# A change to a kernel

A Trainium2 kernel in raw Bass. Each change is traced through the code before it is run; then its result is given, and at the end why.

## The inputs

The reference program's inputs, by name, type and shape:

~~~text
x: float32 [10000, 128]
adj: float32 [10000, 10000]
L0_gnn_item_feat: float32 [10000, 128]
L0_gnn_W_item: float32 [128, 128]
L0_gnn_b_item: float32 [128]
L0_gnn_W_user: float32 [128, 128]
L0_gnn_b_user: float32 [128]
L1_gnn_W: float32 [128, 128]
L1_gnn_a: float32 [256, 1]
~~~

## The kernel

This version passes the check below. Parts that the changes do not touch are left out, as marked.

~~~python
from contextlib import ExitStack
import concourse.bass as bass
from concourse import mybir
ALU = mybir.AluOpType
ACT = mybir.ActivationFunctionType
F32 = mybir.dt.float32
U8 = mybir.dt.uint8
U32 = mybir.dt.uint32
AX_X = mybir.AxisListType.X
P = 128
D = 128
Q = 32
A = P // Q
IB = 512
TPB = IB // P
SB = 2 * IB
SPC = 8
LN_EPS = 1e-5
SLOPE = 0.2
F_CAP = 75.0
EMPTY = 1e-18
LOWEST = -3.0e38
def resnorm_two_graph_layers(nc, x, adj, item, w_item, b_item, w_user, b_user, w_att, a_att, out):
    N = x.shape[0]
    NB = N // IB
    TAIL = N - NB * IB
    TG = -(-TAIL // Q)
    TW = TG * Q
    STEPS = -(-N // P)
    WIN = STEPS * Q
    BASE = [0, WIN, 2 * WIN, N - WIN]
    DUP = 3 * WIN - BASE[3]
    NC = -(-STEPS // SPC)
    LS = STEPS - (NC - 1) * SPC
    NP = NB * IB + IB
    HC = NC // 2
    RAW = 5
    HG = IB // Q // 2
    PW = 2 * SPC * Q
    UPB = NC
    HALVES = 2 * NC
    NK = (NB + 1) // 2
    KW = IB + TAIL
    TZ = D + 2
    OD = D + 1
    SG = 4
    SGROUPS = -(-STEPS // SG)
    S1 = 64
    SPLIT = STEPS - 2 * SPC
    ITEM_GROUPS = [(0,), (1,), (2,)] + [(c, c + 1) for c in range(3, NC - 1, 2)] + [(NC - 1,)]
    WB = IB // 4
    assert NC % 2 == 0 and NB % 2 == 1 and UPB % RAW == 0 and 0 < DUP < P and TG > HG and NK == NC
    assert TAIL == 2 * P + 16 and S1 % SG == 0 and BASE[3] + S1 * Q <= NB * IB and BASE[3] + Q * Q <= (NB - 2) * IB
    def steps_of(c):
        return SPC if c < NC - 1 else LS
    with ExitStack() as ctx:
        def sb(name, shape, dt=F32):
            return ctx.enter_context(nc.sbuf_tensor(name, shape, dt))
        def sem(name):
            return ctx.enter_context(nc.semaphore(name))
        mask_dram = nc.dram_tensor("mask_scratch", [NB + 1, P, NC * WB], U32, kind="Internal").ap()
        x1_dram = nc.dram_tensor("x1_scratch", [NP, D], F32, kind="Internal").ap()
        t_dram = nc.dram_tensor("t_scratch", [1, NP], F32, kind="Internal").ap()
        s_dram = nc.dram_tensor("s_scratch", [1, NP], F32, kind="Internal").ap()
# ... lines 65 to 89 left out
        x_in = area_s[:, 0, :]
# ... lines 91 to 97 left out
        ident = z_right[:, 0:P]
        ones = sb("ones", [P, P])
        drop_last = sb("drop_last", [P, P])
        w_in = sb("w_in", [P, 3, D])
        w_t = sb("w_t", [P, 3, D])
# ... lines 103 to 111 left out
        empty_sums = sb("empty_sums", [P, 1])
        ts_col = sb("ts_col", [P, 2, TPB])
        ts_row = sb("ts_row", [2 * TPB, P])
        t_max = sb("t_max", [P, NB + 2])
        t_part = sb("t_part", [P, 1])
        t_top = sb("t_top", [1, 1])
        shift = sb("shift", [P, 4])
        t_blocks = sb("t_blocks", [P, 3 * Q])
        t_cols = sb("t_cols", [P, 3 * Q])
        a_col = sb("a_col", [P, STEPS])
        ab_col = sb("ab_col", [P, STEPS])
        c_col = sb("c_col", [P, STEPS])
        den_inv = sb("den_inv", [P, 2 * TPB])
        stats = sb("stats", [P, 2 * TPB, 6])
        mv = sb("mv", [P, 2 * TPB, 2])
        std_o = sb("std_o", [P, 2 * TPB])
        rstd_o = sb("rstd_o", [P, 2 * TPB])
        mean_r = sb("mean_r", [P, 2 * TPB])
        banks = [ctx.enter_context(nc.psum_tensor(f"bank{i}", [P, IB], F32)) for i in range(8)]
        acc1 = banks[0:2]
        ps_z, ps_tst = banks[3:5], banks[5]
        item_banks = (banks[4:6], banks[2:4])
        h_banks = (banks[0:2], banks[6:8])
        ps_setup = banks[6:8]
        acc2 = (banks[0:2], banks[2:4])
        ps_out = banks[4:7]
        ps_top = banks[7]
        weights_loaded = sem("weights_loaded")
        constants_made = sem("constants_made")
        weights_turned = sem("weights_turned")
        weights_turned_sb = sem("weights_turned_sb")
        wa_product = sem("wa_product")
        wa_sb = sem("wa_sb")
        setup_products = sem("setup_products")
        z_right_made = sem("z_right_made")
        item_loaded = [sem(f"item_loaded{i}") for i in range(len(ITEM_GROUPS))]
# ... lines 148 to 156 left out
        h_product = sem("h_product")
        h_ready = sem("h_ready")
        h_cleared = sem("h_cleared")
        adj_loaded = [sem(f"adj_loaded{i}") for i in range(RAW)]
        half_turned = sem("half_turned")
# ... lines 162 to 167 left out
        x_loaded = sem("x_loaded")
        x_turned = sem("x_turned")
# ... lines 170 to 230 left out
        block = ctx.enter_context(nc.Block())
        def blocks(eng, body):
            body(0, 0, IB, True)
            body(1, 1, IB, False)
            body(2, 0, IB, False)
            with eng.Fori(3, NB - 1, 2) as k:
                body(k, 1, IB, False)
                body(k + 1, 0, IB, False)
            body(NB, 1, TW, False)
        def super_blocks(eng, body):
            body(0, 0, SB, True)
            body(1, 1, SB, False)
            with eng.Fori(1, NK // 2 - 1) as half:
                body(2 * half, 0, SB, False)
                body(2 * half + 1, 1, SB, False)
            body(NK - 2, 0, SB, False)
            body(NK - 1, 1, KW, False)
        def is_first(k):
            return isinstance(k, int) and k == 0
        def tiles_of(width):
            return [(t, min(P, width - t * P)) for t in range(-(-width // P))]
        PARTS = [(0, IB // P), (IB // P, len(tiles_of(KW)))]
        def last_rows(n):
            return min(P, KW - n * P)
        def last_sums_at(t):
            return (ps_out[t // 2], (t % 2) * OD) if t < PARTS[0][1] else (ps_out[2], (t - PARTS[1][0]) * OD)
        def prob_of(k, b):
            late = isinstance(k, int) and k == NK - 1 and b >= SPLIT + SPC
            return prob_late[:, b - SPLIT - SPC, :] if late else prob[:, b % SPC, :]
        def load_adjacency(eng, k, u, width, quarters):
            pair, half, slot = u // 2, u % 2, u % RAW
            cols = PW if pair < HC - 1 else (SPC + LS) * Q
            if u >= RAW:
                v = u - RAW
                eng.wait_ge(half_turned, k * HALVES + 4 * (v // 2) + v % 2 + 3)
            elif not is_first(k):
                v = u + UPB - RAW
                eng.wait_ge(half_turned, (k - 1) * HALVES + 4 * (v // 2) + v % 2 + 3)
            for a in quarters:
                lo = BASE[a] + pair * PW
                if half == 0 or width == IB:
                    src = adj[bass.ds(k * IB + half * HG * Q, HG * Q), lo:lo + cols].rearrange("(g i) w -> i g w", i=Q)
                    dst = raw[a * Q:(a + 1) * Q, slot, :, 0:cols]
                else:
                    rows = TAIL - HG * Q
                    src = adj[N - rows:N, lo:lo + cols]
                    dst = raw[a * Q:a * Q + rows, slot, 0, 0:cols]
                eng.dma_start(dst, src).then_inc(adj_loaded[slot], 16)
        def load_items(eng, group, quarters):
            chunks = ITEM_GROUPS[group]
            n = steps_of(chunks[0])
            for a in quarters:
                lo = BASE[a] + chunks[0] * SPC * Q
                rows = item[lo:lo + len(chunks) * n * Q, :]
                home = h[a * Q:(a + 1) * Q, chunks[0] * SPC:chunks[0] * SPC + len(chunks) * n, :]
                if n == SPC:
                    rows = rows.rearrange("(c j s) d -> j c (s d)", c=len(chunks), j=Q)
                    home = home.rearrange("p (c s) d -> p c (s d)", c=len(chunks))
                else:
                    rows = rows.rearrange("(s j) d -> j s d", j=Q)
                eng.dma_start(home, rows).then_inc(item_loaded[group], 16)
        @block.sync
        def _(sp):
            sp.dma_start(w_in[:, 0, :], w_item).then_inc(w_item_loaded, 16)
            load_items(sp, 0, (0, 1))
            sp.dma_start(vectors[:, 0:D], b_item.rearrange("(a d) -> a d", a=1)).then_inc(vectors_loaded, 16)
            sp.dma_start(vectors[:, D:3 * D], a_att.rearrange("d a -> a d")).then_inc(vectors_loaded, 16)
            sp.dma_start(vectors[:, 3 * D:4 * D], b_user.rearrange("(a d) -> a d", a=1)).then_inc(vectors_loaded, 16)
            for group in range(1, len(ITEM_GROUPS)):
                load_items(sp, group, (0, 1))
            for u in range(RAW):
                load_adjacency(sp, 0, u, IB, (0, 1))
            sp.dma_start(w_in[:, 1, :], w_user).then_inc(weights_loaded, 16)
            sp.dma_start(x_in, x[0:IB, :].rearrange("(p t) d -> p (t d)", t=TPB)).then_inc(x_loaded, 16)
            def load_x(k, width):
                sp.wait_ge(x_turned, k)
                blocks_in = x_in.rearrange("p (b f) -> p b f", f=Q)
                for a in range(A):
                    cols = slice(a * Q, (a + 1) * Q)
                    if width == IB:
                        src = x[bass.ds(k * IB, IB), cols].rearrange("(b i) f -> i b f", i=Q)
                        sp.dma_start(blocks_in[a * Q:(a + 1) * Q, :, :], src).then_inc(x_loaded, 16)
                    else:
                        full = TAIL // Q
                        src = x[NB * IB:NB * IB + full * Q, cols].rearrange("(b i) f -> i b f", i=Q)
                        sp.dma_start(blocks_in[a * Q:(a + 1) * Q, 0:full, :], src).then_inc(x_loaded, 16)
                        rest = TAIL - full * Q
                        sp.dma_start(blocks_in[a * Q:a * Q + rest, full, :], x[N - rest:N, cols]).then_inc(x_loaded, 16)
            def block_loads(k, par, width, first):
                for u in range(UPB):
                    if first and u < RAW:
                        continue
                    if u == 0:
                        load_x(k, width)
                    load_adjacency(sp, k, u, width, (0, 1))
            blocks(sp, block_loads)
            def load_mask(k, par):
                for half in range(2):
                    src = mask_dram[bass.ds(2 * k + half, 1), :, :].rearrange("o p (c w) -> (o p) c w", w=WB)
                    sp.dma_start(packed_in[:, par, :, half * WB:(half + 1) * WB], src).then_inc(mask_loaded[par], 16)
            def load_x1(k):
                if not is_first(k):
                    sp.wait_ge(residual2_added, k)
                sp.dma_start(x1_in.rearrange("p (t d) -> p t d", d=D),
                             x1_dram[bass.ds(k * SB, SB), :].rearrange("(t p) d -> p t d", p=P)).then_inc(x1_loaded, 16)
            def load_t(part):
                for lo in ((0,) if part == 0 else (Q, 2 * Q)):
                    n = min(STEPS, lo + Q) - lo
                    for a in range(A):
                        src = t_dram[:, BASE[a] + lo * Q:BASE[a] + (lo + n) * Q].rearrange("o (s j) -> (o s) j", j=Q)
                        sp.dma_start(t_blocks[a * Q:a * Q + n, lo:lo + Q], src).then_inc(t_loaded[part], 16)
            def load_right(part):
                lo, hi = ((0, S1 // 2), (S1 // 2, S1), (S1, STEPS))[part]
                for a in range(A):
                    rows = x1_dram[BASE[a] + lo * Q:BASE[a] + hi * Q, :]
                    sp.dma_start(awh[a * Q:(a + 1) * Q, lo:hi, :], rows.rearrange("(s j) d -> j s d", j=Q)).then_inc(awh_loaded[part], 16)
            last = NB * HALVES
            sp.wait_ge(h_ready, NC)
            for half in range(2):
                sp.wait_ge(masks_stored[half], 16 * 4)
# ... lines 351 to 354 left out
            sp.wait_ge(x1_stored_dram, 16 * NB)
            sp.wait_ge(half_turned, last + 2 * 6)
            load_right(0)
            sp.wait_ge(half_turned, last + 2 * 8)
            load_right(1)
            sp.wait_ge(chunk_contracted, NC * (NB + 1))
# ... lines 361 to 364 left out
            load_right(2)
            sp.wait_ge(half_turned, last + HALVES)
            sp.wait_ge(s_stored_dram, 16 * (NB + 1))
            sp.dma_start(f_row[:, SB:NP], s_dram[:, SB:NP].to_broadcast([P, NP - SB])).then_inc(s_loaded[1], 16)
            for half in range(2):
                sp.wait_ge(masks_stored[half], 16 * (NB + 1))
            def layer2(k, par, width, first):
                if not (isinstance(k, int) and k >= NK - 1):
                    if not (isinstance(k, int) and k >= NK - 2):
                        sp.wait_ge(mask_unpacked, (k + 1) * NC)
                        load_mask(k + 2, par)
                    load_x1(k + 1)
# ... lines 377 to 382 left out
            sp.wait_ge(last_rows_dve, 3)
            sp.dma_start(out[lo + IB + 2 * P:N, :], o_out[0:TAIL - 2 * P, IB // P + 2, :]).then_inc(rows_stored, 16)
        @block.gpsimd
        def _(pool):
            nc.gpsimd.memset(ones[:, :], 1.0).then_inc(constants_made, 1)
            nc.gpsimd.memset(ident, 0.0).then_inc(constants_made, 1)
            pool.wait_ge(constants_made, 2)
            nc.gpsimd.affine_select(out=ident, in_=ident, compare_op=ALU.not_equal, fill=1.0, base=0,
                                    pattern=[[-1, P]], channel_multiplier=1).then_inc(constants_made, 1)
            for n in range(SPC):
                bit = 1 << (SPC - 1 - n)
                nc.gpsimd.memset(bit_of.bitcast(U8)[:, 4 * n:4 * n + 4], bit)
                last = nc.gpsimd.memset(bit_inv[:, n:STEPS:SPC], 1.0 / bit)
            last.then_inc(constants_made, 1)
            nc.gpsimd.memset(eps_col[:, :], LN_EPS)
            nc.gpsimd.memset(x1_acc[:, :], 0.0)
            nc.gpsimd.memset(t_blocks[:, :], 0.0)
            nc.gpsimd.memset(t_max[:, :], LOWEST).then_inc(constants_made, 1)
            pool.wait_ge(constants_made, 4)
            nc.gpsimd.affine_select(out=drop_last[:, :], in_=ident, compare_op=ALU.not_equal, fill=-1.0, base=1 - P,
                                    pattern=[[0, P]], channel_multiplier=1).then_inc(constants_made, 1)
            pool.wait_ge(constants_made, 6)
            nc.gpsimd.affine_select(out=drop_last[:, :], in_=drop_last[:, :], compare_op=ALU.not_equal, fill=0.0, base=2 - 2 * P,
                                    pattern=[[1, P]], channel_multiplier=1).then_inc(constants_made, 1)
            whole = DUP // Q
            pool.wait_ge(constants_made, 7)
            nc.gpsimd.memset(bit_inv[3 * Q:P, 0:whole], 0.0).then_inc(constants_made, 1)
            pool.wait_ge(constants_made, 8)
            nc.gpsimd.memset(bit_inv[3 * Q:3 * Q + DUP % Q, whole:whole + 1], 0.0).then_inc(constants_made, 1)
            pool.wait_ge(constants_made, 9)
            pool.wait_ge(h_ready, 1)
            nc.gpsimd.memset(h[3 * Q:P, 0:whole, :], 0.0).then_inc(h_cleared, 1)
            pool.wait_ge(h_cleared, 1)
            nc.gpsimd.memset(h[3 * Q:3 * Q + DUP % Q, whole:whole + 1, :], 0.0).then_inc(h_cleared, 1)
        @block.tensor
        def _(pe):
            def item_transposes(c):
                for group, chunks in enumerate(ITEM_GROUPS):
                    if c == chunks[0]:
                        pe.wait_ge(item_loaded[group], 16 * A)
                if c >= 2:
                    pe.wait_ge(item_turned_sb, c - 1)
                order = ident.rearrange("p (a g j) -> p g a j", a=A, j=Q // SPC) if steps_of(c) == SPC else ident
                for s in range(steps_of(c)):
                    to = item_banks[c % 2][s // 4][:, (s % 4) * P:(s % 4 + 1) * P]
                    mm = nc.tensor.transpose(to, h[:, c * SPC + s, :], order)
                mm.then_inc(item_turned, 1)
            def h_products(c):
                n = steps_of(c)
                pe.wait_ge(item_turned_sb, c + 1)
                if c >= 2:
                    pe.wait_ge(h_ready, c - 1)
                for s in range(n):
                    mm = nc.tensor.matmul(h_banks[c % 2][s // 4][:, (s % 4) * D:(s % 4 + 1) * D],
                                          item_t[:, c % 2, s * P:(s + 1) * P], w_t[:, 0, :], start=True, stop=True)
                mm.then_inc(h_product, 1)
            def keep_busy(bank, n):
                for _ in range(n):
                    nc.tensor.matmul(bank[:, 0:P], ones[:, :], ones[:, :], start=True, stop=True)
            pe.wait_ge(constants_made, 1)
            for a in range(A):
                rows = slice(a * Q, (a + 1) * Q)
                nc.tensor.matmul((banks[0], banks[1], banks[3], banks[6])[a][:, 0:2 * P], ones[rows, :],
                                 ones[rows, None, :].to_broadcast([Q, 2, P]), start=True, stop=True, tile_position=(a * Q, 0))
            keep_busy(banks[1], 6)
            pe.wait_ge(constants_made, 3)
            pe.wait_ge(w_item_loaded, 16)
            nc.tensor.transpose(ps_setup[0][:, 0:D], w_in[:, 0, :], ident).then_inc(w_item_turned, 1)
            item_transposes(0)
            item_transposes(1)
            pe.wait_ge(vectors_loaded, 48)
            nc.tensor.matmul(ps_setup[1][:, 0:D], ones[0:1, :], vectors[0:1, 0:D], start=True, stop=True)
            for n, lo in enumerate((2 * D, D, 3 * D)):
                mm = nc.tensor.matmul(ps_setup[1][:, D + n:D + n + 1], vectors[0:1, lo:lo + D], ones[0:1, 0:1], start=True, stop=True)
            mm.then_inc(vectors_spread, 1)
            pe.wait_ge(w_item_turned_sb, 1)
            for c in range(NC):
                if 1 <= c < NC - 1:
                    item_transposes(c + 1)
                if c == 1:
                    pe.wait_ge(vectors_sb, 1)
                h_products(c)
            def weight_products(c):
                if c == 4:
                    pe.wait_ge(weights_loaded, 16 * 2)
                    for n in (1, 2):
                        mm = nc.tensor.transpose(banks[3 + n][:, 0:D], w_in[:, n, :], ident)
                    mm.then_inc(weights_turned, 1)
                if c == 5:
                    pe.wait_ge(x_loaded, 16)
                    for t in range(TPB):
                        mm = nc.tensor.transpose(banks[2][:, t * P:(t + 1) * P], x_in[:, t * D:(t + 1) * D], ident)
                    mm.then_inc(first_x_turned, 1)
                if c == 6:
                    pe.wait_ge(weights_turned_sb, 1)
                    nc.tensor.matmul(banks[3][:, 0:2], w_t[:, 2, :], a_cols[:, :], start=True, stop=True).then_inc(wa_product, 1)
                if c == 7:
                    pe.wait_ge(wa_sb, 1)
                    nc.tensor.matmul(ps_setup[0][:, 0:2], ones[:, :], w_ts[:, :], start=True, stop=True)
                    pe.wait_ge(constants_made, 7)
                    nc.tensor.matmul(ps_setup[1][:, 0:D], drop_last[:, :], w_in[:, 2, :], start=True, stop=True).then_inc(setup_products, 1)
            def z_rows(k, width):
                pe.wait_ge(residual_added, k + 1)
                if is_first(k):
                    pe.wait_ge(z_right_made, 1)
                else:
                    pe.wait_ge(x1_rows_ready, k)
                for t, m in tiles_of(width):
                    mm = nc.tensor.matmul(ps_z[t // 2][0:m, (t % 2) * TZ:(t % 2 + 1) * TZ], yz[:, t * P:t * P + m], z_right[:, :],
                                          start=True, stop=True)
                mm.then_inc(z_rows_ready, 1)
            def scores_back(k):
                pe.wait_ge(scores_made, k + 1)
                if not is_first(k):
                    pe.wait_ge(scores_sb, k)
                nc.tensor.transpose(ps_tst[0:2 * TPB, 0:P], ts_col[:, :, :].rearrange("p o t -> p (o t)"), ident).then_inc(scores_turned, 1)
            def contract(k, par, width, first):
                live = width if width == IB else TAIL
                for c in range(NC):
                    if first:
                        pe.wait_ge(h_ready, c + 1)
                        if c == 0:
                            pe.wait_ge(h_cleared, 2)
                    pe.wait_ge(half_turned, k * HALVES + 2 * c + 2)
                    if c == 0 and not (isinstance(k, int) and k < 2):
                        pe.wait_ge(relu_done, k - 1)
                    if c == (8 if first else 4):
                        pe.wait_ge(x_turned, k + 1)
                        if first:
                            pe.wait_ge(weights_turned_sb, 1)
                        nc.tensor.matmul(acc1[par][:, 0:live], w_t[:, 1, :], x_t[:, 0:live], start=False, stop=False)
                    for s in range(steps_of(c)):
                        mm = nc.tensor.matmul(acc1[par][:, 0:live], h[:, c * SPC + s, :],
                                              adj_t[:, c % 2, s * width:s * width + live],
                                              start=(c == 0 and s == 0), stop=(c == NC - 1 and s == LS - 1))
                    mm.then_inc(chunk_contracted, 1)
                    if first:
                        weight_products(c)
                    else:
                        if c == 2:
                            z_rows(k - 1, IB)
                        if c == 7:
                            scores_back(k - 1)
            blocks(pe, contract)
            keep_busy(ps_out[2], 4)
            z_rows(NB, TAIL)
            keep_busy(ps_out[2], 10)
            pe.wait_ge(top_partial, 1)
            nc.tensor.transpose(ps_top[0:1, 0:P], t_part[:, :], ident).then_inc(top_turned, 1)
            pe.wait_ge(top_found, 1)
            nc.tensor.matmul(ps_top[:, P:P + 1], ones[0:1, :], t_top[0:1, 0:1], start=True, stop=True).then_inc(top_broadcast, 1)
            scores_back(NB)
            keep_busy(ps_out[2], 15)
            def out_products(k, width):
                pe.wait_ge(sums_sb, 2 * (k + 1))
                if not is_first(k):
                    pe.wait_ge(exp_done, k)
                for t, m in tiles_of(width):
                    mm = nc.tensor.matmul(ps_out[t // 3][0:m, (t % 3) * OD:(t % 3 + 1) * OD], sums[:, t * P:t * P + m], w_fin[:, :],
                                          start=True, stop=True)
                mm.then_inc(out_product, 1)
            def layer2(k, par, width, first):
                if not (isinstance(k, int) and k < 2):
                    pe.wait_ge(sums_sb, 2 * (k - 1))
                for b in range(STEPS):
# ... lines 548 to 560 left out
                    if first and b == 40:
                        pe.wait_ge(x1_summed, NB + 1)
                        for t in range(TPB):
                            mm = nc.tensor.matmul(ps_top[:, 0:1], x1_acc[:, t * P:(t + 1) * P], ones[:, 0:1],
                                                  start=t == 0, stop=t == TPB - 1)
                        mm.then_inc(x1_sum_product, 1)
            super_blocks(pe, layer2)
            def last_products(part):
                pe.wait_ge(sums_sb, 2 * (NK - 1) + part + 1)
                for t in range(*PARTS[part]):
                    bank, at = last_sums_at(t)
                    mm = nc.tensor.matmul(bank[:, at:at + OD], sums[:, t * P:(t + 1) * P], w_fin[:, :], start=True, stop=True)
                mm.then_inc(last_product, 1)
            for b in range(SPLIT, STEPS):
                right = nc.tensor.matmul(acc2[1][1][:, 0:TAIL], awh[:, b, :], prob_of(NK - 1, b)[:, IB:KW], start=False, stop=b == STEPS - 1)
# ... lines 576 to 581 left out
        def _(dve):
            dve.wait_ge(w_item_turned, 1)
            nc.vector.tensor_copy(w_t[:, 0, :], ps_setup[0][:, 0:D]).then_inc(w_item_turned_sb, 1)
            dve.wait_ge(vectors_spread, 1)
            nc.vector.tensor_copy(a_cols[:, :], ps_setup[1][:, D:D + 2])
# ... lines 587 to 589 left out
            def half_transposed(k, c, half, width):
                u = 2 * (c // 2) + half
                steps = steps_of(c)
                groups = HG if half == 0 or width == IB else TG - HG
                if c % 2 == 0:
                    dve.wait_ge(adj_loaded[u % RAW], (k * (UPB // RAW) + u // RAW + 1) * (16 * A))
                if half == 0 and not (is_first(k) and c < 2):
                    dve.wait_ge(chunk_contracted, k * NC + c - 1)
                    dve.wait_ge(mask_made, k * NC + c - 1)
                dst = adj_t[:, c % 2, 0:steps * width].rearrange("p (s g i) -> p s g i", s=steps, i=Q)[:, :, half * HG:half * HG + groups, :]
                src = raw[:, u % RAW, 0:groups, (c % 2) * SPC * Q:((c % 2) * SPC + steps) * Q].rearrange("p g (s i) -> p s g i", i=Q)
                nc.vector.transpose(dst, src).then_inc(half_turned, 1)
            def residual(k, width):
                dve.wait_ge(relu_done, k + 1)
                nc.vector.tensor_tensor(yz[:, 0:width], yz[:, 0:width], x_t[:, 0:width], ALU.add).then_inc(residual_added, 1)
            def x_transposed(k, width):
                if is_first(k):
                    dve.wait_ge(first_x_turned, 1)
                    nc.vector.tensor_copy(x_t.rearrange("p (i t) -> p i t", t=TPB),
                                      banks[2][:, :].rearrange("p (t i) -> p i t", t=TPB)).then_inc(x_turned, 1)
                    return
                dve.wait_ge(x_loaded, (1 if width == IB else 5) * 16 + 64 * k)
                dve.wait_ge(residual_added, k)
                nc.vector.transpose(x_t[:, 0:width], x_in[:, 0:width]).then_inc(x_turned, 1)
            def z_of(t):
                return ps_z[t // 2], (t % 2) * TZ
            def row_stats1(k, width):
                dve.wait_ge(z_rows_ready, k + 1)
                tiles = tiles_of(width)
                for t, m in tiles:
                    bank, at = z_of(t)
                    last = nc.vector.bn_stats(stats[0:m, t, :], bank[0:m, at:at + D])
                last.then_inc(norm1_stats, 1)
                dve.wait_ge(norm1_stats, k + 1)
                nc.vector.nop(nofuse=True)
                for t, m in tiles:
                    last = nc.vector.bn_aggr(mv[0:m, t, :], stats[0:m, t, :])
                last.then_inc(norm1_moments, 1)
            def scores(k, width):
                nt = len(tiles_of(width))
# ... lines 630 to 634 left out
                for q in range(-(-nt // 2)):
                    m = min(2, nt - 2 * q)
                    last = nc.vector.tensor_tensor(ts_col[:, :, 2 * q:2 * q + m].rearrange("p o t -> p t o"),
                                                   ps_z[q][:, 0:m * TZ].rearrange("p (t d) -> p t d", d=TZ)[:, :, D:TZ],
                                                   rstd_o[:, 2 * q:2 * q + m, None].to_broadcast([P, m, 2]), ALU.mult)
                last.then_inc(scores_made, 1)
                dve.wait_ge(scores_made, k + 1)
                if width == IB:
                    nc.vector.reduce_max(t_max[:, bass.ds(k, 1)], ts_col[:, 0, :], AX_X).then_inc(t_max_taken, 1)
                else:
                    nc.vector.reduce_max(t_max[:, NB:NB + 1], ts_col[:, 0, 0:2], AX_X)
                    nc.vector.tensor_copy(t_max[0:TAIL - 2 * P, NB + 1:NB + 2], ts_col[0:TAIL - 2 * P, 0, 2:3]).then_inc(t_max_taken, 1)
            def normed(k, width):
                if not is_first(k):
                    dve.wait_ge(x1_stored_dram, 16 * k)
                    dve.wait_ge(x1_summed, k)
                for t, m in tiles_of(width):
                    bank, at = z_of(t)
                    last = nc.vector.tensor_scalar(x1_rows[0:m, t, :], bank[0:m, at:at + D], mv[0:m, t, 0:1],
                                                   rstd_o[0:m, t:t + 1], ALU.subtract, ALU.mult)
                last.then_inc(x1_rows_ready, 1)
            def summed(k, width):
                dve.wait_ge(x1_rows_ready, k + 1)
                if width == IB:
                    nc.vector.tensor_tensor(x1_acc[:, :], x1_acc[:, :], x1_rows.rearrange("p t d -> p (t d)"), ALU.add).then_inc(x1_summed, 1)
                else:
                    dve.wait_ge(x1_summed, k)
                    nc.vector.tensor_tensor(x1_acc[:, 0:2 * D], x1_acc[:, 0:2 * D], x1_rows[:, 0:2, :].rearrange("p t d -> p (t d)"), ALU.add)
                    live = TAIL - 2 * P
                    nc.vector.tensor_tensor(x1_acc[0:live, 2 * D:3 * D], x1_acc[0:live, 2 * D:3 * D], x1_rows[0:live, 2, :], ALU.add).then_inc(x1_summed, 1)
            packs = packing[:, :].rearrange("p (s w) -> p s w", w=WB)
            def pack1(k, c, width):
                dve.wait_ge(mask_made, k * NC + c + 1)
                w = width // 4
                m = mask_out[:, c % 2, 0:SPC * width].bitcast(U32).rearrange("p (s w) -> p s w", s=SPC)
                nc.vector.scalar_tensor_tensor(out=packs[:, 0:4, 0:w], in0=m[:, 0:4, :], scalar=4, in1=m[:, 4:8, :],
                                               op0=ALU.logical_shift_left, op1=ALU.bitwise_or).then_inc(packed_to_4, 1)
            def pack2(k, c, width):
                dve.wait_ge(packed_to_4, k * NC + c + 1)
                w = width // 4
                nc.vector.scalar_tensor_tensor(out=packs[:, 4:6, 0:w], in0=packs[:, 0:2, 0:w], scalar=2, in1=packs[:, 2:4, 0:w],
                                               op0=ALU.logical_shift_left, op1=ALU.bitwise_or).then_inc(packed_to_2, 1)
            def pack3(k, c, width):
                dve.wait_ge(packed_to_2, k * NC + c + 1)
                if c % HC == 0 and not is_first(k):
                    dve.wait_ge(masks_stored[c // HC], 16 * k)
                w = width // 4
                at = (c % HC) * WB
                nc.vector.scalar_tensor_tensor(out=packed[:, c // HC, at:at + w], in0=packs[:, 4, 0:w], scalar=1,
                                               in1=packs[:, 5, 0:w], op0=ALU.logical_shift_left, op1=ALU.bitwise_or).then_inc(packed_to_1, 1)
            for c in range(NC):
                if c == NC - 3:
                    half_transposed(0, 0, 0, IB)
                if c == NC - 1:
                    half_transposed(0, 0, 1, IB)
                n = steps_of(c)
                dve.wait_ge(h_product, c + 1)
                for q in range(-(-n // 4)):
                    m = min(4, n - 4 * q)
                    last = nc.vector.tensor_tensor(h[:, c * SPC + 4 * q:c * SPC + 4 * q + m, :],
                                                   h_banks[c % 2][q][:, 0:m * D].rearrange("p (s d) -> p s d", d=D),
                                                   b_item_row[:, None, :].to_broadcast([P, m, D]), ALU.add)
                last.then_inc(h_ready, 1)
            def transposes(k, par, width, first):
                for c in range(NC):
                    one = (k, c - 1, width) if c >= 1 else (k - 1, NC - 1, IB)
                    two = (k, c - 2, width) if c >= 2 else (k - 1, NC + c - 2, IB)
                    if not (first and c == 0):
                        half_transposed(k, c, 0, width)
                    if not first or c >= 2:
                        pack2(*two)
                    if not (first and c == 0):
                        half_transposed(k, c, 1, width)
                    if not first or c >= 2:
                        pack3(*two)
                    if not first or c >= 1:
                        pack1(*one)
                    if first and c == 5:
                        dve.wait_ge(weights_turned, 1)
                        for n in (1, 2):
                            last = nc.vector.tensor_copy(w_t[:, n, :], banks[3 + n][:, 0:D])
                        last.then_inc(weights_turned_sb, 1)
                    if first and c == 7:
                        dve.wait_ge(wa_product, 1)
                        nc.vector.tensor_copy(w_ts[:, :], banks[3][:, 0:2]).then_inc(wa_sb, 1)
                    if first and c == 9:
                        dve.wait_ge(setup_products, 1)
                        nc.vector.scalar_tensor_tensor(out=z_right[:, D:TZ], in0=ps_setup[0][:, 0:2], scalar=-1.0 / D, in1=w_ts[:, :],
                                                       op0=ALU.mult, op1=ALU.add)
                        nc.vector.tensor_copy(w_fin[:, 0:D], ps_setup[1][:, 0:D])
                        nc.vector.tensor_copy(w_fin[:, D:OD], ident[:, P - 1:P]).then_inc(z_right_made, 1)
                    if not first and c == 2:
                        residual(k - 1, IB)
                    if c == (6 if first else 2):
                        x_transposed(k, width)
                    if not first:
                        if c == 4:
                            row_stats1(k - 1, IB)
                        if c == 5:
                            scores(k - 1, IB)
                            normed(k - 1, IB)
                        if c == 6:
                            summed(k - 1, IB)
            blocks(dve, transposes)
            def unpack(k, par, width, c, steps=None):
                w = width // 4
                lo, hi = steps or (0, steps_of(c))
                n = hi - lo
                if c == 0:
                    dve.wait_ge(mask_loaded[par], (k + 1) * 16 if par == 1 else (k + 2) * 16)
                if is_first(k) and c == 0:
                    dve.wait_ge(chunk_contracted, NC * (NB + 1))
                if not (is_first(k) and c < 2):
                    dve.wait_ge(weights_made, k * STEPS + ((c - 1) * SPC if c > 0 else -LS))
                done = nc.vector.tensor_tensor(unpacked[:, c % 2, lo:hi, 0:w], packed_in[:, par, c, None, 0:w].to_broadcast([P, n, w]),
# ... lines 750 to 767 left out
            def capped(k):
                dve.wait_ge(s_loaded[0 if is_first(k) else 1], 16)
                mine = f_row[:, 0:SB] if is_first(k) else f_row[:, bass.ds(k * SB, SB)]
                nc.vector.tensor_scalar(mine, mine, shift[:, 2:3], None, ALU.min).then_inc(s_capped, 1)
            def ab_columns(part):
                lo, hi = (0, Q) if part == 0 else (Q, STEPS)
                dve.wait_ge(columns_made, part + 1)
                nc.vector.tensor_tensor(ab_col[:, lo:hi], a_col[:, lo:hi], bit_inv[:, lo:hi], ALU.mult).then_inc(ab_made, 1)
# ... lines 776 to 780 left out
            def empty_rows():
                dve.wait_ge(x1_sum_product, 1)
                nc.vector.tensor_scalar(not_last[:, :], ident[:, P - 1:P], -1.0, 1.0, ALU.mult, ALU.add).then_inc(empty_steps, 1)
                dve.wait_ge(empty_steps, 1)
                nc.vector.scalar_tensor_tensor(out=empty_part[:, :], in0=ps_top[:, 0:1], scalar=EMPTY / N, in1=not_last[:, :],
                                               op0=ALU.mult, op1=ALU.mult).then_inc(empty_steps, 1)
                dve.wait_ge(empty_steps, 2)
                nc.vector.scalar_tensor_tensor(out=empty_sums[:, :], in0=ident[:, P - 1:P], scalar=EMPTY, in1=empty_part[:, :],
                                               op0=ALU.mult, op1=ALU.add).then_inc(empty_made, 1)
            def denominators(bank, n):
                return bank[:, 0:n * OD].rearrange("p (t d) -> p t d", d=OD)[:, :, D:OD]
            def reciprocals_of(k, width):
                nt = len(tiles_of(width))
                dve.wait_ge(out_product, k + 1)
                for q in range(-(-nt // 3)):
                    m = min(3, nt - 3 * q)
                    last = nc.vector.reciprocal(den_inv[:, 3 * q:3 * q + m, None], denominators(ps_out[q], m))
                last.then_inc(reciprocals, 1)
            def row_stats2(k, width):
                w = len(tiles_of(width)) * D
# ... lines 801 to 809 left out
                for t, m in tiles_of(width):
                    last = nc.vector.bn_stats(stats[0:m, t, :], quot[0:m, t * D:(t + 1) * D])
                last.then_inc(norm2_stats, 1)
                dve.wait_ge(norm2_stats, k + 1)
                nc.vector.nop(nofuse=True)
                for t, m in tiles_of(width):
                    last = nc.vector.bn_aggr(mv[0:m, t, :], stats[0:m, t, :])
                last.then_inc(norm2_moments, 1)
            def scales2(k, width):
                nt = len(tiles_of(width))
                dve.wait_ge(norm2_deviations, k + 1)
                nc.vector.reciprocal(rstd_o[:, 0:nt], std_o[:, 0:nt]).then_inc(norm2_steps, 1)
                dve.wait_ge(norm2_steps, 2 * k + 1)
                nc.vector.scalar_tensor_tensor(out=mean_r[:, 0:nt], in0=mv[:, 0:nt, 0:1].rearrange("p t o -> p (t o)"), scalar=-1.0,
                                               in1=rstd_o[:, 0:nt], op0=ALU.mult, op1=ALU.mult).then_inc(norm2_steps, 1)
# ... lines 825 to 927 left out
        def _(act):
# ... lines 929 to 932 left out
                load_items(act, group, (2, 3))
            for c in range(NC):
                act.wait_ge(item_turned, c + 1)
                if c in (2, 4, 6):
                    load_adjacency(act, 0, (c - 2) // 2, IB, (2, 3))
                if c >= 2:
                    act.wait_ge(h_product, c - 1)
                n = steps_of(c)
                turned = item_t[:, c % 2, 0:n * P].rearrange("p (q s) -> p s q" if n == SPC else "p (s q) -> p s q", s=n)
                for q in range(-(-n // 4)):
                    m = min(4, n - 4 * q)
                    last = nc.scalar.copy(turned[:, 4 * q:4 * q + m, :], item_banks[c % 2][q][:, 0:m * P].rearrange("p (s q) -> p s q", s=m))
                last.then_inc(item_turned_sb, 1)
            for u in range(3, RAW):
                load_adjacency(act, 0, u, IB, (2, 3))
            act.dma_start(w_in[:, 2, :], w_att).then_inc(weights_loaded, 16)
            def mask_chunk(k, c, width):
                act.wait_ge(half_turned, k * HALVES + 2 * c + 2)
                if not (is_first(k) and c < 2):
                    act.wait_ge(packed_to_4, k * NC + c - 1)
                w = steps_of(c) * width
                nc.scalar.activation(mask_out[:, c % 2, 0:w], adj_t[:, c % 2, 0:w], ACT.Sign).then_inc(mask_made, 1)
            def store_masks(k, half):
                act.wait_ge(packed_to_1, k * NC + (half + 1) * HC)
                act.dma_start(mask_dram[bass.ds(k, 1), :, half * HC * WB:(half + 1) * HC * WB].rearrange("o p w -> (o p) w"),
                              packed[:, half, :]).then_inc(masks_stored[half], 16)
            def loads_ahead(k, c, nxt):
                for u in (c + RAW - 1, c + RAW):
                    if u < UPB:
                        load_adjacency(act, k, u, IB if nxt else TW, (2, 3))
                    elif nxt:
                        load_adjacency(act, k + 1, u - UPB, nxt, (2, 3))
            def relu(k, par, width):
                act.wait_ge(chunk_contracted, NC * (k + 1))
                if not is_first(k):
                    act.wait_ge(z_rows_ready, k)
                nc.scalar.activation(yz[:, 0:width], acc1[par][:, 0:width], ACT.Relu, bias=b_user_col[:, 0:1]).then_inc(relu_done, 1)
            def deviations(k, width):
                nt = len(tiles_of(width))
                act.wait_ge(norm1_moments, k + 1)
                if not is_first(k):
                    act.wait_ge(norm1_reciprocals, k)
                nc.scalar.activation(std_o[:, 0:nt], mv[:, 0:nt, 1:2].rearrange("p t o -> p (t o)"), ACT.Sqrt,
                                     bias=eps_col[:, 0:1]).then_inc(norm1_deviations, 1)
            def x1_stored(k):
                act.wait_ge(x1_rows_ready, k + 1)
                act.dma_start(x1_dram[bass.ds(k * IB, IB), :].rearrange("(t p) d -> p t d", p=P), x1_rows).then_inc(x1_stored_dram, 16)
            def scores_out(k):
                act.wait_ge(scores_turned, k + 1)
                if not is_first(k):
                    act.wait_ge(t_stored_dram, 16 * k)
                    act.wait_ge(s_stored_dram, 16 * k)
                nc.scalar.copy(ts_row[:, :], ps_tst[0:2 * TPB, 0:P]).then_inc(scores_sb, 1)
                act.wait_ge(scores_sb, k + 1)
                act.dma_start(t_dram[:, bass.ds(k * IB, IB)].rearrange("o (t p) -> (o t) p", p=P), ts_row[0:TPB, :]).then_inc(t_stored_dram, 16)
                act.dma_start(s_dram[:, bass.ds(k * IB, IB)].rearrange("o (t p) -> (o t) p", p=P), ts_row[TPB:2 * TPB, :]).then_inc(s_stored_dram, 16)
            def layer1(k, par, width, first, nxt=IB):
                for c in range(NC):
                    if c % 2 == 1:
# ... lines 992 to 1022 left out
            def columns(part):
                lo, hi = (0, Q) if part == 0 else (Q, STEPS)
                act.wait_ge(t_cols_made, part + 1)
                t = t_cols[:, lo:hi]
                nc.scalar.activation(a_col[:, lo:hi], t, ACT.Exp, bias=shift[:, 0:1])
                nc.scalar.activation(c_col[:, lo:hi], t, ACT.Exp, bias=shift[:, 1:2], scale=-(1.0 - SLOPE)).then_inc(columns_made, 1)
            def f_part(k):
                act.wait_ge(s_capped, k + 1)
                mine = f_row[:, 0:SB] if is_first(k) else f_row[:, bass.ds(k * SB, SB)]
                nc.scalar.activation(mine, mine, ACT.Exp, bias=shift[:, 1:2], scale=1.0 - SLOPE).then_inc(f_ready, 1)
            def right_factors(lo, hi):
                for g in range(lo // SG, -(-hi // SG)):
                    n = min(hi, (g + 1) * SG)
                    for b in range(g * SG, n):
                        nc.scalar.activation(awh[:, b, 0:D - 1], awh[:, b, 0:D - 1], ACT.Copy, scale=ab_col[:, b:b + 1])
                    nc.scalar.copy(awh[:, g * SG:n, D - 1:D], ab_col[:, g * SG:n, None]).then_inc(right_ready, 1)
# ... lines 1039 to 1054 left out
            def layer2(k, par, width, first):
# ... lines 1056 to 1073 left out
                for t, m in tiles_of(width):
                    mine, sums_in = slice(t * D, (t + 1) * D), ps_out[t // 3][0:m, (t % 3) * OD:(t % 3) * OD + D]
                    last = nc.scalar.activation(exp_n[0:m, mine], sums_in, ACT.Exp, scale=den_inv[0:m, t:t + 1])
                last.then_inc(exp_done, 1)
                act.wait_ge(norm2_moments, k + 1)
                if not first:
# ... lines 1080 to 1085 left out
                for t, m in tiles_of(width):
                    last = nc.scalar.activation(o_out[0:m, t, :], quot[0:m, t * D:(t + 1) * D], ACT.Identity, bias=mean_r[0:m, t:t + 1],
                                                scale=rstd_o[0:m, t:t + 1])
                last.then_inc(rows_ready, 1)
                act.wait_ge(rows_ready, k + 1)
                rows = out[bass.ds(k * SB, SB), :].rearrange("(t p) d -> p t d", p=P)
                for t in (0, TPB):
                    act.dma_start(rows[:, t:t + TPB, :], o_out[:, t:t + TPB, :]).then_inc(rows_stored, 16)
                if not (isinstance(k, int) and k >= NK - 2):
                    f_part(k + 2)
# ... lines 1096 to 1125 left out
_INS = ['x', 'adj', 'L0_gnn_item_feat', 'L0_gnn_W_item', 'L0_gnn_b_item', 'L0_gnn_W_user', 'L0_gnn_b_user', 'L1_gnn_W', 'L1_gnn_a']
def kernel(**inputs):
# ... lines 1128 to 1133 left out
    for name in _INS:
        a = _np.ascontiguousarray(inputs[name])
        arrays[f"in_{name}_dram"] = a
        args.append(nc.dram_tensor(f"in_{name}_dram", a.shape, _mybir.dt.from_np(a.dtype), kind="ExternalInput").ap())
    out = nc.dram_tensor("out_0_dram", inputs['x'].shape, _mybir.dt.float32, kind="ExternalOutput").ap()
# ... lines 1139 to 1142 left out
~~~

## The check

Each version is built for the chip and then run in the instruction-level simulator with its race detector on. The run must end, and the outputs must be finite and agree with the reference within bounds. A version can fail by a data race, a semaphore race, a deadlock, NaN or inf, wrong values, a read of memory that it has not written, or a refusal by the build. The simulator fills memory that was never written with NaN and refuses most reads of bytes that still belong to an earlier tile.

## Change 1, to the kernel above

~~~diff
--- before.py
+++ after.py
@@ -289,6 +289,20 @@
                 else:
                     rows = rows.rearrange("(s j) d -> j s d", j=Q)
                 eng.dma_start(home, rows).then_inc(item_loaded[group], 16)
+        def load_x(eng, k, width, quarters):
+            eng.wait_ge(x_turned, k)
+            blocks_in = x_in.rearrange("p (b f) -> p b f", f=Q)
+            for a in quarters:
+                cols = slice(a * Q, (a + 1) * Q)
+                if width == IB:
+                    src = x[bass.ds(k * IB, IB), cols].rearrange("(b i) f -> i b f", i=Q)
+                    eng.dma_start(blocks_in[a * Q:(a + 1) * Q, :, :], src).then_inc(x_loaded, 16)
+                else:
+                    full = TAIL // Q
+                    src = x[NB * IB:NB * IB + full * Q, cols].rearrange("(b i) f -> i b f", i=Q)
+                    eng.dma_start(blocks_in[a * Q:(a + 1) * Q, 0:full, :], src).then_inc(x_loaded, 16)
+                    rest = TAIL - full * Q
+                    eng.dma_start(blocks_in[a * Q:a * Q + rest, full, :], x[N - rest:N, cols]).then_inc(x_loaded, 16)
         @block.sync
         def _(sp):
             sp.dma_start(w_in[:, 0, :], w_item).then_inc(w_item_loaded, 16)
@@ -300,29 +314,16 @@
                 load_items(sp, group, (0, 1))
             for u in range(RAW):
                 load_adjacency(sp, 0, u, IB, (0, 1))
-            sp.dma_start(w_in[:, 1, :], w_user).then_inc(weights_loaded, 16)
-            sp.dma_start(x_in, x[0:IB, :].rearrange("(p t) d -> p (t d)", t=TPB)).then_inc(x_loaded, 16)
-            def load_x(k, width):
-                sp.wait_ge(x_turned, k)
-                blocks_in = x_in.rearrange("p (b f) -> p b f", f=Q)
-                for a in range(A):
-                    cols = slice(a * Q, (a + 1) * Q)
-                    if width == IB:
-                        src = x[bass.ds(k * IB, IB), cols].rearrange("(b i) f -> i b f", i=Q)
-                        sp.dma_start(blocks_in[a * Q:(a + 1) * Q, :, :], src).then_inc(x_loaded, 16)
-                    else:
-                        full = TAIL // Q
-                        src = x[NB * IB:NB * IB + full * Q, cols].rearrange("(b i) f -> i b f", i=Q)
-                        sp.dma_start(blocks_in[a * Q:(a + 1) * Q, 0:full, :], src).then_inc(x_loaded, 16)
-                        rest = TAIL - full * Q
-                        sp.dma_start(blocks_in[a * Q:a * Q + rest, full, :], x[N - rest:N, cols]).then_inc(x_loaded, 16)
             def block_loads(k, par, width, first):
                 for u in range(UPB):
                     if first and u < RAW:
                         continue
-                    if u == 0:
-                        load_x(k, width)
+                    if u == RAW and not first:
+                        load_x(sp, k, width, (0, 1))
                     load_adjacency(sp, k, u, width, (0, 1))
+                    if u == RAW and first:
+                        sp.dma_start(w_in[:, 1, :], w_user).then_inc(weights_loaded, 16)
+                        sp.dma_start(x_in, x[0:IB, :].rearrange("(p t) d -> p (t d)", t=TPB)).then_inc(x_loaded, 16)
             blocks(sp, block_loads)
             def load_mask(k, par):
                 for half in range(2):
@@ -506,7 +507,7 @@
                     pe.wait_ge(half_turned, k * HALVES + 2 * c + 2)
                     if c == 0 and not (isinstance(k, int) and k < 2):
                         pe.wait_ge(relu_done, k - 1)
-                    if c == (8 if first else 4):
+                    if c == (8 if first else 5):
                         pe.wait_ge(x_turned, k + 1)
                         if first:
                             pe.wait_ge(weights_turned_sb, 1)
@@ -685,7 +686,7 @@
             for c in range(NC):
                 if c == NC - 3:
                     half_transposed(0, 0, 0, IB)
-                if c == NC - 1:
+                if c == NC - 2:
                     half_transposed(0, 0, 1, IB)
                 n = steps_of(c)
                 dve.wait_ge(h_product, c + 1)
@@ -725,7 +726,7 @@
                         nc.vector.tensor_copy(w_fin[:, D:OD], ident[:, P - 1:P]).then_inc(z_right_made, 1)
                     if not first and c == 2:
                         residual(k - 1, IB)
-                    if c == (6 if first else 2):
+                    if c == (6 if first else 3):
                         x_transposed(k, width)
                     if not first:
                         if c == 4:
@@ -945,7 +946,6 @@
                 last.then_inc(item_turned_sb, 1)
             for u in range(3, RAW):
                 load_adjacency(act, 0, u, IB, (2, 3))
-            act.dma_start(w_in[:, 2, :], w_att).then_inc(weights_loaded, 16)
             def mask_chunk(k, c, width):
                 act.wait_ge(half_turned, k * HALVES + 2 * c + 2)
                 if not (is_first(k) and c < 2):
@@ -959,7 +959,11 @@
             def loads_ahead(k, c, nxt):
                 for u in (c + RAW - 1, c + RAW):
                     if u < UPB:
+                        if u == RAW and not is_first(k):
+                            load_x(act, k, IB if nxt else TW, (2, 3))
                         load_adjacency(act, k, u, IB if nxt else TW, (2, 3))
+                        if u == RAW and is_first(k):
+                            act.dma_start(w_in[:, 2, :], w_att).then_inc(weights_loaded, 16)
                     elif nxt:
                         load_adjacency(act, k + 1, u - UPB, nxt, (2, 3))
             def relu(k, par, width):
~~~

### Trace

1. The hunks, in order.
 - A shared `load_x(eng, k, width, quarters)` is defined; it touches `x_in`, `x_turned`, `x_loaded`.
 - SP: the early `w_user` and `x[0:IB]` loads leave the prologue and are issued in block 0 after adjacency u=5. For later blocks `load_x(sp, ..., (0, 1))` moves from before u=0 to before u=5.
 - PE: the `x_t` matmul moves from c=4 to c=5 in later blocks.
 - DVE prologue: `half_transposed(0, 0, 1, IB)` moves from c=NC-1 to c=NC-2.
 - DVE: `x_transposed` moves from c=2 to c=3 in later blocks.
 - ACT: the `w_att` load moves into `loads_ahead`, and `load_x(act, ..., (2, 3))` is added there.

2. Constants. NC is even and `UPB % RAW == 0` with UPB=NC, so NC is a multiple of 10; NC=10 is used below (HALVES=20). TAIL=272, TG=9, TW=288, full=8, rest=16. Every block has u=0..9, so u==RAW=5 occurs once per block on SP.

3. Does ACT meet u=5 once per block? `for u in (c + RAW - 1, c + RAW)` at c=1 gives 5,6; c=3 gives 7,8; c=5 gives 9 and next block's 0; c=7 gives 1,2; c=9 gives 3,4. The call in `layer1` is partly left out; the printed `if c % 2 == 1:` fits it. The wait `(k * (UPB // RAW) + u // RAW + 1) * (16 * A)` needs ACT's quarters exactly once for each u, so u=5 arises once per block. In the last block `nxt` must be false, or loads for a block NB+1 would be made; then the width is `TW`, as SP's is. Counts are whole.

4. `x_loaded` totals. Block 0 adds 16. Block 1 adds 32 from SP and 32 from ACT, giving 80; DVE waits `16 + 64 * k` = 80. A middle block k=6 ends at 16+384=400, the wait is 400. The tail has two DMAs per quarter, 128 in all: 16+64(NB-1)+128 = 80+64NB, and the wait is `5 * 16 + 64 * k` = 80+64NB. They match.

5. Can increments of two blocks mix now that two queues post? Both queues run `eng.wait_ge(x_turned, k)` before any DMA of block k. `x_turned` reaches k only when `x_transposed(k-1)` has finished, and that instruction followed a wait for the full total of all earlier loads. Block 1's DMAs cannot start before x_turned=1, hence none can fill a wait of block 0. The full total is awaited each time, which is the condition the Trainium skill's DMA page gives for "all data landed"; an intermediate count is never used. No foreign increment can meet a wait.

6. Overwriting `x_in`. Block 0's reader is PE: its transposes post `first_x_turned`, and DVE posts `x_turned` after waiting for that. So x_turned=1 covers PE's reads of `x_in`. Later readers are `nc.vector.transpose(x_t..., x_in...)`, which post `x_turned` themselves. ACT has its own wait, so it does not lean on SP's. The four quarters write disjoint partitions 0-63 and 64-127.

7. Block 0's moved loads. SP issues `w_in[:, 1, :]` and `x_in` after u=5, whose wait is half_turned >= 0+4*0+0+3 = 3. Half 3 is DVE's c=1 half 0. ACT issues `w_att` after its u=5, same wait. PE waits `weights_loaded, 16 * 2` after contracting c=4 and `x_loaded, 16` after c=5. Does half 3 need either? Half 3 itself uses only adjacency loaded in the prologue; the `chunk_contracted` condition starts at c=2. At its c=5 DVE waits `weights_turned`; PE needs only chunk 4 and the two loads for that. At c=6 DVE waits `first_x_turned`, posted after PE's chunk 5, whose halves are already turned. No cycle. Each name is still written before its reader: `w_in[:, 2, :]` is read at c=4 and c=7, both after the wait for 32.

8. Is ACT able to reach u=5 in block 0? Before c=1 it may run `mask_chunk(0, 0)`, needing half_turned 2. That comes from DVE's prologue. The exact place in `layer1` is left out, yet u=6 needs only half 4 and is loaded at the same point in the old code.

9. The prologue move. At c=8 DVE waits `adj_loaded[1]` for 64. SP issued its u=1 quarters earlier; ACT issues its u=1 quarters at c=4 (`(c - 2) // 2` = 1), after item_turned 5. PE's item transposes for c=4 need `item_turned_sb` 3 and no later DVE work. By then DVE has posted h_ready 8, so PE can proceed through c=9's h_products (needs h_ready 8). Nothing loops. Does the destination collide with item data? The area definitions at lines 65-89 are left out. Half 1 fills g=8..15 of each s in `adj_t[:, 0]`, interleaved with half 0, which is already written at c=7 across the same span; a 1024-column `item_t` buffer laid over that slot would be hit by half 0 already. No printed line makes half 1 unsafe.

10. SP's order in block k. Adjacency u=4 has v=9 and waits (k-1)*20+4*4+1+3 = 20k, all halves of block k-1. `load_x` then needs x_turned k, posted at DVE c=3 (or 6) of block k-1, so it is already met. Next u=5 waits 20k+3. DVE at c=3 of block k uses u=2,3, already issued. SP's load of x is thus issued before DVE needs it.

11. ACT's order in block k. Could ACT be waiting for something DVE does only after `x_transposed(k)`? At c=3 `pack1(k, 2)` comes first and waits mask_made k*NC+3, so ACT must already pass mask chunk 2 in that trip. `residual(k-1)` at c=2 needs relu(k-1), also before. The load sits at c=1, whose own waits are x_turned k and half_turned 20k+3 and 20k+4; all precede DVE's c=3. Deviations wait on `norm1_moments`, which DVE makes at c=4; mask chunk 2, needed at c=3, rules out ACT sitting there at c=1. The wait therefore ends.

12. `x_t` across the new places. `dve.wait_ge(residual_added, k)` guards the overwrite after residual(k-1), posted at c=2. PE's earlier read of `x_t` is before chunk_contracted NC*k, which relu awaits, which residual awaits. PE at c=5 waits x_turned k+1. Of PE's chunks in block k, DVE's path to c=3 needs chunk_contracted k*NC+2 only, and PE's z_rows at c=2 needs residual from DVE c=2. PE reaches c=5 after chunk 4, with DVE free to finish c=3. The matmul keeps `start=False` after c=0 and before the stop at c=9, so the sum is unchanged.

13. Reuse of `area_s` after layer 1. Its other tenants are in left-out lines. Does a later turn in block NB open anything? A load awaiting x1_stored_dram 16*NB follows normed(NB-1) at DVE c=5, and `half_turned, last + 2 * 6` is c=5's end; both come after DVE's c=3. The earlier section, after `masks_stored` 16*4, could never have been safe over `x_in`, which is live in every block.

14. Operand legality. ACT and SP may both issue HWDGE copies; a quarter is 32x16 runs of 128 bytes, far below 65,535 descriptors. `k` as a loop value is already used by ACT in waits and `bass.ds`.

15. Weighing. The riskiest new access is ACT's half of the `x_in` write beside SP's; `eng.wait_ge(x_turned, k)` with the full `x_loaded` total closes it. The residual risk lies in the left-out area map and ACT's layer1 order. The forecast is a pass.

Verdict before the run: it passes the check (chance of passing: 88 in 100).

### Result

The version failed with a data race.

~~~text
PsumBankConflict: PSUM bank conflict (core 0): PE WRITE(bank0) and the earlier DVE READ(bank0) both use PSUM bank 0, partitions 0-31, and nothing orders them: the earlier instruction is DVE instruction #23 and engine PE is only synchronized with DVE instructions through #22.
Prior Instruction I-3494 : DVE TensorTensor wait:S[h_product]>=9 out=[dt.float32@area_h_set+8192:[[10112, 128], [1, 512]]] in=[dt.float32@bank0_set:[[512, 128], [1, 512]], dt.float32@b_item_row_set:[[128, 128], [0, 4], [1, 128]]] op=AluOpType.add 
Current Instruction I-892 :  PE Matmult wait:S[half_turned]>=2 out=[dt.float32@bank0_set:[[512, 128], [1, 512]]] in=[dt.float32@adj_t_set:[[8192, 128], [1, 512]], dt.float32@area_h_set:[[10112, 128], [1, 128]]] start_tensor_calc=True stop_tensor_calc=False tile_size=(128, 128) tile_position=(0, 0) 
~~~

## Trying a fix

PE's write of `bank0` (I-892, `half_turned` >= 2) is the first matmul of `contract` in block 0. The earlier DVE read (I-3494, `h_product` >= 9) is the prologue add of c=8, which reads `h_banks[0]`, banks 0 and 1. With NC=10, `half_transposed(0, 0, 1, IB)` used to run at c=9, after that add, so `half_turned` 2 covered it. The line `if c == NC - 2:` puts it before the add. PE otherwise waits only `h_ready` 1 here, and 8 in the last `h_products`; neither covers the add, which posts 9. A repair can order PE after `h_ready` NC-1. One wait at c=0 keeps the moved transpose. The c=9 add reads banks 6 and 7, and bank 1 is first accumulated in block 1.

~~~diff
--- before.py
+++ after.py
@@ -505,4 +505,5 @@
                         if c == 0:
                             pe.wait_ge(h_cleared, 2)
+                            pe.wait_ge(h_ready, NC - 1)
                     pe.wait_ge(half_turned, k * HALVES + 2 * c + 2)
                     if c == 0 and not (isinstance(k, int) and k < 2):
~~~

`h_ready` 9 is posted by the last add of c=8, so the first write of bank 0 follows both reads of banks 0 and 1. DVE needs only `h_product` 9 for it, which PE posts before `contract`, so no cycle arises, and no count changes. ACT's `mask_chunk(0, 0)` also waits `half_turned` 2 and may start earlier; if left-out lines lay `mask_out` over prologue data, a second race would show. That risk looks small. Chance of passing: 87 in 100.

The patched version passed the check.

The run confirms that PE's first accumulation is now ordered behind chunk 8's adds; the patched version was not run on a chip. The patch cures the fault, and the moved transpose stays. Only the first of those adds reads bank 0; the wait also covers the second, which reads bank 1, because `h_ready` is posted once for both. Moving the transpose back to `c == NC - 1` would also mend it, but would take back part of the change. The remark about `mask_out` guesses at left-out lines.

## Why change 1 failed

The rule: a PE write and a DVE read of one PSUM bank and quadrant need an order. The Trainium skill's PSUM page agrees. Before the change, the second half's transpose stood behind chunk 8's adds in DVE's stream, so its increment covered them too.

A chip could be harmed (inferred, not run). The transpose that releases PE's matmul stands directly before DVE's add, which otherwise waits only for `h_product` 9, posted by PE before `contract`, so the two can overlap. For such an overlap the page gives `PSUM_COLLISION` and wrong read data, and an early `start=True` write destroys those of chunk 8's products in bank 0 that are not yet read.

The trace in hindsight. Step 9 went wrong. It examined the early transpose for deadlock and for its SBUF destination, then closed with "No printed line makes half 1 unsafe." It assumed that an earlier increment matters only for the data it announces, and never asked what else PE took from `half_turned >= 2`.

The printed lines were enough to show it: `h_banks` and `acc1` share banks 0 and 1. Step 9 even named PE's largest prologue wait on `h_ready`, 8, but used it only to show progress. The patched version raises that wait to 9 before the first accumulation.

Step 13's "could never have been safe over `x_in`" was false: SP reaches that section only after its own u=9 wait in block NB, `half_turned` at `last + 11`, which DVE posts at c=5, after the last transpose out of `x_in`. Step 15 then ranked the two-queue `x_in` write as riskiest; its counts and waits do hold, but PSUM banks were never visited by the early transpose's check.

To carry over. When an instruction that posts a semaphore is moved earlier on its engine, list the instructions it now precedes and check whether any waiter relied on that increment for them too, especially for reads of a PSUM bank that the waiter will overwrite.
